# A change to a kernel

A Trainium2 kernel in Tile for eight cores. Each change is traced through the code before it is run; then its result is given, and at the end why.

## The inputs

From the reference program:

~~~python
kernel_name = 'mk_metaformer_d1_conv_nchw512_r2_ff7dfa'
~~~

The reference program's inputs, by name, type and shape, before any split over the cores:

~~~text
x: bfloat16 [4, 256, 32, 32]
L0_conv_gn_gamma: bfloat16 [256]
L0_conv_gn_beta: bfloat16 [256]
L0_conv_qkv_w: bfloat16 [768, 256, 16]
L0_conv_qkv_b: bfloat16 [768]
L0_conv_proj_w: bfloat16 [256, 256, 5]
L0_conv_proj_b: bfloat16 [256]
~~~

## The kernel

This version passes the check below. Parts that the changes do not touch are left out, as marked.

~~~python
from contextlib import ExitStack
from itertools import chain
import concourse.bass as bass
import concourse.tile as tile
from concourse import mybir
from concourse.libnrt import PhysicalAddress, logical_to_physical_core_id, get_dma_mask_from_physical
BF = mybir.dt.bfloat16
F32 = mybir.dt.float32
I32 = mybir.dt.int32
ALU = mybir.AluOpType
ACTF = mybir.ActivationFunctionType
AX = mybir.AxisListType
POOL = mybir.EngineType.Pool
PEE = mybir.EngineType.PE
ACTE = mybir.EngineType.Activation
DVEE = mybir.EngineType.DVE
SAFE = 262144.0
# ... lines 18 to 32 left out
def kernel(tc, ins, outs):
# ... lines 34 to 42 left out
    V, S, P, T, Y = nc.vector, nc.scalar, nc.gpsimd, nc.tensor, nc.sync
# ... lines 44 to 50 left out
    ):
# ... lines 52 to 67 left out
        for ct in range(2):
# ... lines 69 to 97 left out
        ident = cp.tile([128, 128], BF, name="ident")
# ... lines 99 to 114 left out
        Z, QK, KZ, VT, HB = [], [], [], [], []
# ... lines 116 to 127 left out
        lsel = cp.tile([128, 128], BF, name="lsel")
        for b in range(2):
# ... lines 130 to 133 left out
            vt = cp.tile([128, 8, 65], BF, name=f"vt{b}")
            VT.append(vt)
            HB.append([cp.tile([64, 516], BF, name=f"hb{b}{hf}") for hf in range(2)])
        hx = [[sp.tile([128, 2, 132], BF, name=f"hx{b}{hf}") for hf in range(2)] for b in range(2)]
        gath = sp.tile([128, 2, 2, 2, 8, 128], BF, name="gath")
        glate = sp.tile([24, 8, 128], BF, name="glate")
        for b in range(2):
            P.memset(QK[b][64:128, :].bitcast(I32), 0)
            P.memset(KZ[b][64:128, :].bitcast(I32), 0)
            P.memset(KZ[b][64:65, :].bitcast(I32), 0x3F803F80)
# ... lines 144 to 151 left out
        ci = cp.tile([128, 5, 16], I32, name="ci")
# ... lines 153 to 165 left out
        def clear():
            P.tensor_copy(out=qbf[:], in_=qb16[:])
            P.tensor_scalar(out=pb8[:], in0=pb16[:], scalar1=0.125, scalar2=None, op0=ALU.mult)
            P.memset(lsel[:], 0.0)
            P.memset(gath[:].rearrange("p b c t r f -> p (b c t r f)").bitcast(I32), 0)
            P.memset(glate[:].rearrange("p r f -> p (r f)").bitcast(I32), 0)
# ... lines 172 to 174 left out
        def wq_tr(ct, b1):
            ps = pp.tile([128, 8, 128], BF, name="wtr", tag="cv", bufs=4)
            for b0 in range(2):
                for j in range(4):
                    k = 4 * j + 2 * b1 + b0
                    T.transpose(ps[:, b0 * 4 + j, :], wn[:, ct * 128:(ct + 1) * 128, k], ident[:])
            return ps
        def wq_ev(ct, b1, ps, eng):
            dst = wqk[:, ct, 6 * b1:6 * b1 + 3:2].rearrange("p i j o -> p i (j o)")
            sv = ps[:].rearrange("p (i j) o -> p i (j o)", i=2)
            if eng is S:
                S.copy(out=dst, in_=sv)
            else:
                V.tensor_copy(out=dst, in_=sv)
# ... lines 189 to 192 left out
        def wq_comb_p(ct, o, a, c, E=P):
            w = wqk[:, ct].rearrange("p i j o -> p i (j o)")
            E.tensor_tensor(out=w[:, o], in0=w[:, a], in1=w[:, c], op=ALU.add)
        def weights_v():
            for b1 in range(2):
                ps = pp.tile([128, 8, 128], BF, name="wvt", tag="s", bufs=2)
                for b0 in range(2):
                    for sl in range(4):
                        j = (sl // 2) + 2 * (sl % 2)
                        k = 4 * j + 2 * b1 + b0
                        T.transpose(ps[:, b0 * 4 + sl, :], wvn[:, :, k], ident[:])
                for b0 in range(2):
                    i = 6 * b1 + 2 * b0
                    dst = wv[:, :, i].rearrange("p t j (h o) -> p t (j h) o", h=2)
                    sv = ps[:, b0 * 4:b0 * 4 + 4].rearrange("p s (t o) -> p t s o", t=2)
# ... lines 208 to 213 left out
        def weights_p():
            for ct in range(2):
                for k0 in (0, 4):
                    ks = list(range(k0, min(k0 + 4, 5)))
                    ps = pp.tile([128, 8, 128], BF, name="wpt", tag="s", bufs=2)
                    for i, k in enumerate(ks):
                        for ot in range(2):
                            T.transpose(ps[:, i * 2 + ot, :], pn[:, ot, ct * 128:(ct + 1) * 128, k], ident[:])
                    n = len(ks)
                    S.copy(out=pT[:, ct, k0:k0 + n, :].rearrange("p k o -> p (k o)"),
                           in_=ps[:, 0:2 * n].rearrange("p a o -> p (a o)"))
                    yield
        class Norm:
            def __init__(self, b):
                self.b, self.xs, self.z = b, x_sb[b], Z[b]
                self.co = co_t[b]
                self.xsq = kp.tile([128, 2, 1024], BF, name="xsq", tag="xsq", bufs=2)
                self.me = kp.tile([128, 8], F32, name="me", tag="me")
                self.var = kp.tile([128, 8], F32, name="var", tag="var")
                self.r = kp.tile([128, 8], F32, name="r", tag="r")
                self.nmr = kp.tile([128, 8], F32, name="nmr", tag="nmr")
                self.gs = kp.tile([128, 8, 4, 16], BF, name="gs", tag="gs")
                self.gm = kp.tile([32, 2], F32, name="gm", tag="gm")
                self.gv = kp.tile([32, 1], F32, name="gv", tag="gv")
                self.ad = kp.tile([128, 2, 2], F32, name="ad", tag="ad")
            def sq(self, ct, E):
                i, o = self.xs[:, ct], self.xsq[:, ct]
                if E is S:
                    S.activation(out=o, in_=i, func=ACTF.Square)
                else:
                    E.tensor_tensor(out=o, in0=i, in1=i, op=ALU.mult)
            def pss_mm(self, q):
                if q == 0:
                    self.pss = pp.tile([128, 2, 8], F32, name="pss", tag="av", bufs=1)
                sr = (self.xs, self.xsq)[q]
                for j in range(8):
                    for ct in range(2):
                        T.matmul(self.pss[:, q, j:j + 1], lhsT=sr[:, ct, j * 128:(j + 1) * 128], rhs=ones[:],
                                 start=ct == 0, stop=ct == 1)
            def pst_mm(self, q):
                if q == 0:
                    self.pst = pp.tile([128, 8, 4, 16], F32, name="pst", tag="ptr", bufs=1)
                sr = (self.xs, self.xsq)[q]
                for j in range(8):
                    for ct in range(2):
                        T.matmul(self.pst[:, j, 2 * q + ct, :], lhsT=sr[:, ct, j * 128:(j + 1) * 128], rhs=gind[:],
                                 start=True, stop=True)
            def sums(self):
                sm = kp.tile([128, 2, 8], F32, name="sm", tag="sm", bufs=1)
                V.tensor_reduce(out=sm[:].rearrange("p q j -> p j q"),
                                in_=self.pst[:].rearrange("p j (q t) g -> p j q (t g)", q=2), axis=AX.X, op=ALU.add)
                self.pss = sm
            def stat(self):
                me, var = self.me, self.var
                V.tensor_scalar(out=me[:], in0=self.pss[:, 0], scalar1=1.0 / 256, scalar2=None, op0=ALU.mult)
                V.tensor_tensor(out=var[:], in0=me[:], in1=me[:], op=ALU.mult)
                ex = kp.tile([128, 8], F32, name="ex", tag="ex")
                V.tensor_scalar(out=ex[:], in0=self.pss[:, 1], scalar1=1.0 / 256, scalar2=1e-6, op0=ALU.mult,
# ... lines 272 to 278 left out
            def co_a(self):
                V.scalar_tensor_tensor(out=self.co[:, :, 2], in0=self.me[:], scalar=-1.0, in1=self.r[:],
                                       op0=ALU.mult, op1=ALU.mult)
            def co_b(self):
                co, r, nmr = self.co, self.r, self.nmr
                V.scalar_tensor_tensor(out=nmr[:], in0=self.me[:], scalar=-1.0, in1=r[:], op0=ALU.mult, op1=ALU.mult)
                V.tensor_tensor(out=co[:, :, 5], in0=r[:], in1=r[:], op=ALU.mult)
                V.tensor_tensor(out=co[:, :, 3], in0=nmr[:], in1=nmr[:], op=ALU.mult)
                V.scalar_tensor_tensor(out=co[:, :, 1], in0=nmr[:], scalar=2.0, in1=r[:], op0=ALU.mult, op1=ALU.mult)
            def prb_mm(self, hf, q):
                if hf == 0 and q == 0:
                    self.rb = kp.tile([128, 2, 1024], BF, name="rb", tag="rb", bufs=1)
                    self.u = kp.tile([128, 2, 1024], BF, name="u", tag="u", bufs=1)
                cv = hf == 1 and self.b == 0
                prb = pp.tile([128, 512], F32, name="prb", tag="cv" if cv else "s", bufs=4 if cv else 2)
                for jj in range(4):
                    j = hf * 4 + jj
                    T.matmul(prb[:, jj * 128:(jj + 1) * 128],
                             lhsT=self.co[:, j, 2 * q:2 * q + 1].to_broadcast([128, 128]),
                             rhs=ident[:], start=True, stop=True)
                return prb
            def rb_ev(self, hf, q, prb, E):
                o = self.rb[:, q, hf * 512:(hf + 1) * 512]
# ... lines 302 to 305 left out
            def pg_mm(self):
                self.pg = pp.tile([32, 2], F32, name="pg", tag="av", bufs=1)
                n = 0
                for j in range(8):
                    for lhsT, c in ((self.gs[:, j, 0:2, :].rearrange("p t g -> p (t g)"), 0), (eights[:], 2),
                                    (self.gs[:, j, 2:4, :].rearrange("p t g -> p (t g)"), 4)):
                        T.matmul(self.pg[:], lhsT=lhsT, rhs=self.co[:, j, c:c + 2], start=n == 0, stop=n == 23)
                        n += 1
            def uh(self, hf, q):
                sl = slice(hf * 512, hf * 512 + 512)
                V.tensor_tensor(out=self.u[:, :, sl], in0=(self.u if q else self.xs)[:, :, sl],
                                in1=self.rb[:, q, sl].unsqueeze(1).to_broadcast([128, 2, 512]),
                                op=ALU.add if q else ALU.mult)
            def gm_a(self):
                V.tensor_scalar(out=self.gm[:, 0:1], in0=self.pg[:, 0:1], scalar1=1.0 / 8192, scalar2=None, op0=ALU.mult)
                V.tensor_scalar(out=self.gm[:, 1:2], in0=self.pg[:, 1:2], scalar1=1.0 / 8192, scalar2=1e-5, op0=ALU.mult,
                                op1=ALU.add)
            def gm_b(self):
                V.tensor_tensor(out=self.gv[:], in0=self.gm[:, 0:1], in1=self.gm[:, 0:1], op=ALU.mult)
# ... lines 325 to 327 left out
                S.activation(out=self.gm[:, 1:2], in_=self.gv[:], func=ACTF.Exp, scale=-0.5)
            def pe_mm(self):
                self.pe = pp.tile([128, 2, 2], F32, name="pe", tag="av", bufs=1)
                for ct in range(2):
                    T.matmul(self.pe[:, ct, :], lhsT=exp_g[:, ct * 128:(ct + 1) * 128], rhs=self.gm[:],
                             start=True, stop=True)
            def ad_op(self):
                ad, pe = self.ad, self.pe
                V.tensor_tensor(out=ad[:, 0], in0=pe[:, :, 1], in1=gbf[:, 0], op=ALU.mult)
                V.tensor_tensor(out=ad[:, 1], in0=pe[:, :, 0], in1=ad[:, 0], op=ALU.mult)
                V.tensor_tensor(out=ad[:, 1], in0=gbf[:, 1], in1=ad[:, 1], op=ALU.subtract)
            def zz(self, ct, E, a, n):
                uv = self.u[:, ct].rearrange("p (n f) -> p f n", f=4)
                sc, bi = self.ad[:, 0, ct:ct + 1], self.ad[:, 1, ct:ct + 1]
                if E is S:
                    S.activation(out=self.z[:, a:a + n, ct, 2:258], in_=uv[:, 1 + a:1 + a + n], func=ACTF.Identity,
                                 scale=sc, bias=bi)
                elif a == 3:
                    E.tensor_scalar(out=self.z[:, 3, ct, 1:257], in0=uv[:, 0], scalar1=sc, scalar2=bi,
                                    op0=ALU.mult, op1=ALU.add)
                else:
                    E.tensor_scalar(out=self.z[:, a, ct, 2:258], in0=uv[:, 1 + a], scalar1=sc, scalar2=bi,
                                    op0=ALU.mult, op1=ALU.add)
        G = {}
        def pre(b):
            z = Z[b]
            g = kp.tile([128, 9, 2, L], BF, name="g", tag="g")
            f = kp.tile([128, 2, 2, L], BF, name="f", tag="f", bufs=1)
            G[b] = [g[:, i] if i != 4 else z[:, 3] for i in range(9)]
            def sub(o, a, c):
                V.tensor_tensor(out=o, in0=a, in1=c, op=ALU.subtract)
            def sh(a):
# ... lines 360 to 367 stand in the diff
            yield
            sub(g[:, 1], z[:, 1], z[:, 3])
            yield
            sub(lo(g[:, 7]), sh(z[:, 1]), lo(z[:, 3]))
            yield
            sub(lo(g[:, 5]), sh(z[:, 0]), lo(z[:, 3]))
            sub(f[:, 1], z[:, 2], z[:, 1])
            yield
            sub(lo(g[:, 2]), lo(f[:, 1]), lo(g[:, 5]))
            sub(lo(g[:, 8]), sh(f[:, 1]), lo(g[:, 5]))
            yield
        def conv_qk(b):
            O = {}
            for i0 in (0, 1, 2):
                m1 = pp.tile([128, 256], F32, name="m1", tag="cv", bufs=4)
                mA = pp.tile([128, 2, 256], F32, name="mA", tag="cv", bufs=4)
                order = ((0, mA[:, 0]), (2, mA[:, 1]), (1, m1[:]))
                if b == 1 or i0 == 2:
                    order = (order[2], order[0], order[1])
                s1 = kp.tile([128, 256], F32, name="s1", tag="s1", bufs=2)
                for n1, (i1, dst) in enumerate(order):
                    i = 3 * i1 + i0
                    n = 0
                    for ct in range(2):
                        for j in range(4):
                            T.matmul(dst, lhsT=wqk[:, ct, i, j, :], rhs=G[b][i][:, ct, j:j + 256],
                                     start=n == 0, stop=n == 7)
                            n += 1
                    if i1 == 1:
                        if i0 == 1:
                            S.activation(out=s1[:], in_=m1[:], func=ACTF.Identity, bias=qbf[:, 0:1])
                        else:
                            S.copy(out=s1[:], in_=m1[:])
                    if n1 != 2:
                        yield
                o = kp.tile([128, 2, 256], F32, name=f"o{i0}", tag=f"o{i0}", bufs=1)
                V.tensor_tensor(out=o[:], in0=mA[:], in1=s1[:].unsqueeze(1).to_broadcast([128, 2, 256]), op=ALU.add)
                O[i0] = o
                if i0 != 0:
                    a0 = i0 - 1
                    for half, dstt, E in ((0, QK[b], V), (1, KZ[b], V)):
                        ps = slice(half * 64, half * 64 + 64)
                        dv = dstt[0:64, :].rearrange("p (n a c) -> p c a n", a=2, c=2)[:, a0]
                        E.tensor_tensor(out=dv, in0=O[2 * a0][ps], in1=O[1][ps], op=ALU.add)
                yield
        VAB = {}
        def conv_v(b):
            vab = kp.tile([128, 1032], BF, name="vab", tag="vab")
            VAB[b] = vab
            O = {}
            for i0 in (1, 0, 2):
                mt = {}
                for i1 in (1, 0, 2):
                    i = 3 * i1 + i0
                    mt[i1] = pp.tile([128, NV], F32, name=f"mv{i1}", tag="cv", bufs=4)
                    n = 0
                    for ct in range(2):
                        for j in range(2):
                            T.matmul(mt[i1][:], lhsT=wv[:, ct, i, j, :], rhs=G[b][i][:, ct, j:j + NV],
                                     start=n == 0, stop=n == 3)
                            n += 1
                    if i1 == 1:
                        s1 = kp.tile([128, NV], F32, name="s1v", tag="s1", bufs=2)
                        o = kp.tile([128, 2, NV], F32, name=f"ov{i0}", tag=f"o{i0}", bufs=1)
                        O[i0] = o
                        if i0 == 1:
                            S.activation(out=s1[:], in_=mt[1][:], func=ACTF.Identity, bias=qbf[:, 1:2])
                        else:
                            S.copy(out=s1[:], in_=mt[1][:])
                    else:
                        V.tensor_tensor(out=o[:, i1 // 2], in0=mt[i1][:], in1=s1[:], op=ALU.add)
                    if i1 != 2:
                        yield
                if i0 != 1:
                    a0 = 0 if i0 == 0 else 1
                    dv = vab[:].rearrange("p (n a c) -> p c a n", a=2, c=2)[:, a0]
                    V.tensor_tensor(out=dv, in0=o[:], in1=O[1][:], op=ALU.add)
                yield
# ... lines 446 to 452 stand in the diff
                i = a[:].rearrange("p (n a c) -> p c a n", a=2, c=2)[:, a0]
                if a0 == 0:
                    P.tensor_tensor(out=o, in0=i, in1=i, op=ALU.mult)
# ... lines 456 to 501 stand in the diff
                T.matmul(pv[:, s, :], lhsT=VAB[b][:, s * 128:s * 128 + 128], rhs=iab[:, 0], start=True, stop=False)
                T.matmul(pv[:, s, :], lhsT=VAB[b][:, s * 128 + 8:s * 128 + 136], rhs=iab[:, 1], start=False, stop=True)
            V.tensor_copy(out=VT[b][:, :, 0:64], in_=pv[:])
        PT = {}
        def scores(b, hf):
# ... lines 507 to 513 stand in the diff
                S.activation(out=pt[:, s, :], in_=ps[:], func=ACTF.Exp, scale=0.125)
                yield
        def attend(b, hf):
            pt = PT[b, hf]
            pa = pp.tile([128, 4, 65], F32, name="pa", tag="av", bufs=1)
            for t in range(4):
                for s in range(8):
                    T.matmul(pa[:, t, :], lhsT=pt[:, s, t * 128:(t + 1) * 128], rhs=VT[b][:, s, :],
                             start=s == 0, stop=s == 7)
                if t < 3:
                    yield
            rec = kp.tile([128, 4], F32, name="rec", tag="rec")
            V.reciprocal(out=rec[:], in_=pa[:, :, 64])
            ht = kp.tile([128, 4, 64], BF, name="ht", tag="ht")
            V.tensor_tensor(out=ht[:], in0=pa[:, :, 0:64], in1=rec[:].unsqueeze(2).to_broadcast([128, 4, 64]),
                            op=ALU.mult)
            yield
            ph = pp.tile([64, 512], BF, name="ph", tag="ptr", bufs=1)
            for t in range(4):
                T.transpose(ph[:, t * 128:(t + 1) * 128], ht[:, t, :], ident[:])
            V.tensor_copy(out=HB[b][hf][:, 2:514], in_=ph[:])
            if hf == 0:
                V.tensor_copy(out=HB[b][1][:, 0:2], in_=ph[:, 510:512])
            yield
        def extra(b):
            pe2 = pp.tile([128, 8, 2], F32, name="pe2", tag="ptr", bufs=1)
            for s in range(8):
                T.matmul(pe2[:, s, :], lhsT=KZ[b][:, s * 128:(s + 1) * 128], rhs=QK[b][:, 512:514], start=True, stop=True)
            pt2 = kp.tile([128, 8, 2], BF, name="pt2", tag="pt2", bufs=1)
            S.activation(out=pt2[:], in_=pe2[:], func=ACTF.Exp, scale=0.125)
            yield
            pa2 = pp.tile([2, 65], F32, name="pa2", tag="ptr", bufs=1)
            for s in range(8):
                T.matmul(pa2[:], lhsT=pt2[:, s, :], rhs=VT[b][:, s, :], start=s == 0, stop=s == 7)
            rec2 = kp.tile([2, 1], F32, name="rec2", tag="rec2", bufs=1)
            V.reciprocal(out=rec2[:], in_=pa2[:, 64:65])
            ht2 = kp.tile([2, 64], BF, name="ht2", tag="ht2", bufs=1)
            V.tensor_scalar(out=ht2[:], in0=pa2[:, 0:64], scalar1=rec2[:], scalar2=None, op0=ALU.mult)
            yield
            ph2 = pp.tile([64, 2], BF, name="ph2", tag="ptr", bufs=1)
            T.transpose(ph2[:], ht2[:], ident[0:2, 0:2])
# ... lines 555 to 557 left out
        def resid(b):
            res = kp.tile([128, 2, 256], F32, name="res", tag="res", bufs=1)
            rr = kp.tile([128, 2, 4], F32, name="rr", tag="rr")
            pxp = pp.tile([128, 2, 256], BF, name="pxp", tag=("ptr", "av")[b], bufs=1)
            px = kp.tile([128, 2, 256], BF, name="px", tag="px")
            for tt in range(2):
                for ct in range(2):
                    T.transpose(pxp[:, tt, ct * 128:(ct + 1) * 128], xq[:, ct, b, tt, :], ident[:])
            V.tensor_copy(out=px[:], in_=pxp[:])
            yield
            for tt in range(2):
                bs = kp.tile([128, 6], F32, name="bs", tag="bs")
                V.bn_stats(out=bs[:], in_=px[:, tt])
                V.bn_aggr(out=rr[:, tt, 0:2], in_=bs[:])
            S.activation(out=rr[:, :, 2], in_=rr[:, :, 1], func=ACTF.Ln, bias=eps_t[:, 1:2])
            S.activation(out=rr[:, :, 2], in_=rr[:, :, 2], func=ACTF.Exp, scale=-0.5)
            yield
            V.scalar_tensor_tensor(out=rr[:, :, 3], in0=rr[:, :, 0], scalar=-1.0, in1=rr[:, :, 2],
                                   op0=ALU.mult, op1=ALU.mult)
            V.tensor_scalar(out=rr[:, :, 2], in0=rr[:, :, 2], scalar1=1.0, scalar2=None, op0=ALU.add)
            for tt in range(2):
                V.tensor_scalar(out=res[:, tt], in0=px[:, tt], scalar1=rr[:, tt, 2:3], scalar2=rr[:, tt, 3:4],
                                op0=ALU.mult, op1=ALU.add)
            yield
            hl = kp.tile([128, 2, 2, 256], BF, name="hl", tag="hl")
            RES[b] = hl
            V.tensor_copy(out=hl[:, 0], in_=res[:])
            V.tensor_tensor(out=hl[:, 1], in0=res[:], in1=hl[:, 0], op=ALU.subtract)
            yield
        PO = {}
        GRP = [(0, (0,)), (0, (1,)), (1, (0,)), (1, (1,))]
        def proj(g):
            b, hfs = GRP[g]
            po = pp.tile([128, len(hfs), 256], F32, name="po", tag="cv", bufs=4)
            PO[g] = po
            for tt, hf in enumerate(hfs):
                T.matmul(po[:, tt, :], lhsT=eights[0:1, 0:1].to_broadcast([1, 128]), rhs=pb8[0:1, :], start=tt == 0,
                         stop=False, skip_group_check=True)
                for i in range(2):
                    T.matmul(po[:, tt, :], lhsT=ident[:], rhs=RES[b][:, i, hf, :], start=False, stop=False,
                             skip_group_check=True)
            yield
            for tt, hf in enumerate(hfs):
                n = 0
                for ct in range(2):
                    for k in range(5):
                        T.matmul(po[:, tt, :], lhsT=hx[b][hf][:, ct, k:k + 128], rhs=pT[:, ct, k, :],
# ... lines 605 to 608 left out
        def ffn(g):
# ... lines 610 to 612 left out
            def tl(shape, dt, name):
                return kp.tile(shape, dt, name=name, tag=name, bufs=2)
# ... lines 615 to 623 left out
            V.tensor_scalar(out=nn[:], in0=t[:, 0, 0:64], scalar1=mv[:, 0:1], scalar2=rr[:], op0=ALU.subtract,
                            op1=ALU.mult)
            V.scalar_tensor_tensor(out=nr[:, 1:2], in0=mv[:, 0:1], scalar=-1.0, in1=rr[:], op0=ALU.mult, op1=ALU.mult)
# ... lines 627 to 629 left out
            fl = tl([128, 2], I32, "fl")
            act = tl([128, 1], F32, "act")
            P.tensor_scalar(out=hp[:, 1:4:2], in0=nn[:, 39:41], scalar1=0.5, scalar2=None, op0=ALU.is_gt)
            P.tensor_scalar(out=hp[:, 0:1], in0=nn[:, 0:1], scalar1=0.5, scalar2=2.0, op0=ALU.is_gt, op1=ALU.mult)
            P.tensor_scalar(out=hp[:, 2:3], in0=hp[:, 3:4], scalar1=hp[:, 1:2], scalar2=None, op0=ALU.is_gt)
            P.tensor_scalar(out=fl[:], in0=hp[:, 1:3], scalar1=hp[:, 0:1], scalar2=7.5, op0=ALU.mult, op1=ALU.mult)
            P.tensor_scalar(out=act[:], in0=hp[:, 2:3], scalar1=hp[:, 1:2], scalar2=hp[:, 0:1], op0=ALU.add,
                            op1=ALU.mult)
            hm = tl([128, 3, 16], F32, "hm")
            w0 = nn[:, 32:48]
            V.scalar_tensor_tensor(out=hm[:], in0=bass.AP(w0.tensor, w0.offset, [w0.ap[0], [8, 3], [1, 16]]),
                                   scalar=0.5, in1=code[:], op0=ALU.is_gt, op1=ALU.mult)
            ix = tl([128, 3], I32, "ix")
            V.tensor_reduce(out=ix[:], in_=hm[:], axis=AX.X, op=ALU.max)
# ... lines 644 to 647 left out
            sh = tl([128, 3], I32, "sh")
# ... lines 649 to 653 left out
            ri = tl([128, 2], I32, "ri")
# ... lines 655 to 658 left out
            if split:
                dg = tl([128, 128], BF, "dg")
                S.activation(out=dg[:], in_=ident[:], func=ACTF.Copy, scale=act[:, 0:1])
            else:
                e = tl([128, 24], BF, "e")
                V.tensor_tensor(out=e[:], in0=eq[:, 0], in1=eq[:, 1], op=ALU.add)
                V.scalar_tensor_tensor(out=o16[:, 64:88], in0=e[:], scalar=act[:, 0:1], in1=rg[:], op0=ALU.mult,
# ... lines 666 to 670 left out
            pf = pp.tile([128, 2, 128], BF, name="pf", tag="ptr", bufs=1)
            for ct in range(2):
                T.transpose(pf[:, ct], o16[:, ct * 128:(ct + 1) * 128], ident[:])
# ... lines 674 to 677 left out
            pl = pp.tile([24, 128], F32, name="pl", tag="av", bufs=1)
            T.matmul(pl[:], lhsT=rg[:], rhs=ident[:], start=True, stop=False)
            T.matmul(pl[:], lhsT=eq[:, 0], rhs=dg[:], start=False, stop=False)
            T.matmul(pl[:], lhsT=eq[:, 1], rhs=dg[:], start=False, stop=True)
            V.tensor_copy(out=ol[:, 0], in_=pl[:])
            yield
        if True:
            def send_h(g):
                b, hfs = GRP[g]
                for arm in tc.SwitchCoreId([POOL]):
                    r = arm.logical % 8
                    h = r % 4
                    ps = _phys(arm, r)
                    tr, taken = [], 0
                    for hf in hfs:
                        for d in range(4):
                            pd = _phys(arm, r - h + d)
                            m = _pick(get_dma_mask_from_physical(ps, pd), taken, 4 // len(hfs))
                            taken |= m
                            pa = PhysicalAddress.from_phys(pd, node_id=arm.node_id_4)
                            dst = hx[b][hf][(h % 2) * 64:(h % 2) * 64 + 64, h // 2, :]
                            tr.append(bass.RemoteDMATransfer(
                                dma_engine_mask=m, src=HB[b][hf][:, d * 128:d * 128 + 132],
                                dst=bass.Dst(dst, rid=pa.rid, pnc=pa.pnc, write_sem=cc.sems[g].sem)))
                    cc.remote_dma_fused(tr)
                cc.wait_inc(cc.sems[g], 16, acquire=[hx[b][hf][:] for hf in hfs])
            def send_o(g, late):
                b, hfs = GRP[g]
                sem = cc.sems[4 + g + late]
                og = OG[g][late]
                for arm in tc.SwitchCoreId([POOL]):
                    r = arm.logical % 8
                    ps, pd = _phys(arm, r), _phys(arm, 0)
                    m = get_dma_mask_from_physical(ps, pd)
                    pa = PhysicalAddress.from_phys(pd, node_id=arm.node_id_4)
                    if late:
                        parts = [(og[:, tt], glate[:, r, :]) for tt, hf in enumerate(hfs)]
                    else:
                        parts = [(og[:, ct, tt], gath[:, b, ct, hf, r, :]) for ct in range(2) for tt, hf in enumerate(hfs)]
                    tr, taken = [], 0
                    for sr, dst in parts:
                        mm = _pick(m, taken, bin(m).count("1") // len(parts))
                        taken |= mm
                        tr.append(bass.RemoteDMATransfer(
                            dma_engine_mask=mm, src=sr,
                            dst=bass.Dst(dst, rid=pa.rid, pnc=pa.pnc, write_sem=sem.sem)))
                    cc.remote_dma_fused(tr)
                    if r == 0:
                        tot = sum(bin(get_dma_mask_from_physical(_phys(arm, s), pd)).count("1") for s in range(8))
                        cc.wait_inc(sem, tot, acquire=[glate[:]] if late else [gath[:, b, :, hf] for hf in hfs])
            def store(g, c0, c1, eng):
                b, hfs = GRP[g]
                for hf in hfs:
                    ov = out.rearrange("(a b) c h w -> b c a (h w)", a=2)[b, c0:c1, :, hf * 512:hf * 512 + 512]
                    if (c0, c1) == (64, 88):
                        sv = glate[:]
                    else:
                        sv = gath[c0 % 128:(c1 - 1) % 128 + 1, b, c0 // 128, hf]
                    eng.dma_start(out=ov, in_=sv.rearrange("p (a q) f -> p a (q f)", a=2))
            def run(g):
                for _ in g:
                    pass
            def step(g, n=1):
                for _ in range(n):
                    next(g, None)
            def warm(n):
                w = pp.tile([128, 512], F32, name="warm", tag="cv", bufs=4)
                for i in range(n):
                    T.matmul(w[:], lhsT=ident[:], rhs=x_sb[0][:, 0, 0:512], start=True, stop=True)
            A, B = Norm(0), Norm(1)
            p0, p1 = pre(0), pre(1)
            with tc.manual_schedule(engines={PEE, DVEE, ACTE, POOL}):
                A.sq(0, V)
                A.sq(1, V)
                A.pss_mm(0)
                A.pss_mm(1)
                A.pst_mm(0)
                A.pst_mm(1)
                A.stat()
                A.gs_ev()
                A.co_a()
                b00 = A.prb_mm(0, 0)
                b01 = A.prb_mm(0, 1)
                b10 = A.prb_mm(1, 0)
                b11 = A.prb_mm(1, 1)
                A.co_b()
                A.rb_ev(0, 0, b00, S)
                A.rb_ev(0, 1, b01, S)
                A.rb_ev(1, 0, b10, S)
                A.rb_ev(1, 1, b11, S)
                A.pg_mm()
                A.uh(0, 0)
                A.uh(0, 1)
                A.gm_a()
                A.gm_b()
                A.gm_c()
# ... lines 774 to 803 stand in the diff
                    wq_comb_p(1, o, a, c, V)
                run(p0)
                wq_comb_p(0, 5, 2, 8, V)
# ... lines 807 to 814 stand in the diff
                B.sums()
                B.gs_ev()
                B.stat()
                B.co_a()
                step(c0)
                step(wvg)
# ... lines 821 to 949 stand in the diff
                step(q3)
                run(f2)
                send_o(2, 0)
                store(2, 128, 256, Y)
                store(2, 0, 128, Y)
                run(q3)
                step(f3, 3)
                send_o(3, 0)
                store(3, 128, 256, Y)
                store(3, 0, 64, S)
                store(3, 88, 128, Y)
                run(f3)
                send_o(3, 1)
                store(3, 64, 88, S)
~~~

## The check

Each version is built for the chip and then run in the instruction-level simulator with its race detector on. The run must end, and the outputs must be finite and agree with the reference within bounds. A version can fail by a data race, a semaphore race, a deadlock, NaN or inf, wrong values, a read of memory that it has not written, or a refusal by the build. The simulator fills memory that was never written with NaN and refuses most reads of bytes that still belong to an earlier tile. Tile gives a tile its slot at its first write; tiles of one tag take their slots in the order in which the code first writes them, while other ready work may be reordered; a deadlock over slots is found when the kernel is built. The race detector takes semaphore waits and drains, with what follows from them, as order. Queue order serves between TensorE's matmuls and transposes, except in the row-tile case below; on another engine it does not order a compute instruction's write after an earlier compute instruction's read, whatever the distance. It also counts as data races, when nothing orders them, two engines on one PSUM bank and 32-partition quadrant, reads included; two matmuls from different row tiles of one tiling mode into one bank and quadrant; and two Pool instructions in which different Q7 cores both read or both write the same 16 partitions, the cores being counted from each operand's start partition. A wait on an engine's compute instruction covers its earlier compute instructions. Most reads of SBUF or PSUM bytes last written under another tensor's name are refused, padding included.

## Change 1, to the kernel above

~~~diff
--- before.py
+++ after.py
@@ -360,8 +360,8 @@
                 return a[:, :, 1:L]
             def lo(a):
                 return a[:, :, 0:L - 1]
+            sub(f[:, 0], z[:, 0], z[:, 1])
             sub(g[:, 3], z[:, 2], z[:, 3])
-            sub(f[:, 0], z[:, 0], z[:, 1])
             sub(g[:, 0], f[:, 0], g[:, 3])
             yield
             sub(lo(g[:, 6]), sh(f[:, 0]), lo(g[:, 3]))
@@ -446,7 +446,7 @@
         SQ = {}
         def squares(b, a0):
             if a0 == 0:
-                sq = kp.tile([128, 2, 1024], BF, name="sq", tag=("u", "rb")[b], bufs=1)
+                sq = kp.tile([128, 2, 1024], BF, name="sq", tag="xsq", bufs=2)
                 SQ[b] = sq
             for q, a in ((0, QK[b]), (1, KZ[b])):
                 o = SQ[b][:, q].rearrange("p (n a c) -> p c a n", a=2, c=2)[:, a0]
@@ -456,46 +456,42 @@
                 else:
                     S.activation(out=o, in_=i, func=ACTF.Square)
         mxn = cp.tile([128, 2, 2], BF, name="mxn")
-        flag = cp.tile([1, 1], I32, name="flag")
+        flags = [cp.tile([1, 1], I32, name=f"flag{b}") for b in range(2)]
         def bound1(b):
-            pn2 = pp.tile([128, 2, 8], F32, name="pn2", tag="av", bufs=1)
+            pn2 = pp.tile([128, 2, 8], F32, name="pn2", tag=("av", "ptr")[b], bufs=1)
             for q in range(2):
                 for j in range(8):
                     T.matmul(pn2[:, q, j:j + 1], lhsT=SQ[b][:, q, j * 128:(j + 1) * 128], rhs=ones[:],
                              start=True, stop=True)
             V.tensor_reduce(out=mxn[:, b], in_=pn2[:], axis=AX.X, op=ALU.max)
-        def bound2():
-            pr = pp.tile([1, 4, 128], F32, name="pr", tag="av", bufs=1)
-            for i in range(4):
-                T.matmul(pr[:, i, :], lhsT=mxn[:, i // 2, i % 2:i % 2 + 1], rhs=ident[:], start=True, stop=True)
-            m4 = kp.tile([1, 2, 2], F32, name="m4", tag="m4")
-            V.tensor_reduce(out=m4[:].rearrange("p a b -> p (a b)"), in_=pr[:], axis=AX.X, op=ALU.max)
-            m2 = kp.tile([1, 2], F32, name="m2", tag="m2")
-            V.tensor_tensor(out=m2[:], in0=m4[:, :, 0], in1=m4[:, :, 1], op=ALU.mult)
-            m1 = kp.tile([1, 1], F32, name="mm", tag="mm")
-            V.tensor_tensor(out=m1[:], in0=m2[:, 0:1], in1=m2[:, 1:2], op=ALU.max)
-            V.tensor_scalar(out=flag[:], in0=m1[:], scalar1=SAFE, scalar2=None, op0=ALU.is_gt)
-        def true_max():
-            f = nc.values_load(flag[0:1, 0:1], engines=[PEE, DVEE], min_val=0, max_val=1,
+        def bound2(b):
+            pr = pp.tile([1, 2, 128], F32, name="pr", tag=("av", "ptr")[b], bufs=1)
+            for i in range(2):
+                T.matmul(pr[:, i, :], lhsT=mxn[:, b, i:i + 1], rhs=ident[:], start=True, stop=True)
+            m4 = kp.tile([1, 2], F32, name="m4", tag="m4")
+            V.tensor_reduce(out=m4[:], in_=pr[:], axis=AX.X, op=ALU.max)
+            V.tensor_scalar(out=flags[b][:], in0=m4[:, 0:1], scalar1=m4[:, 1:2], scalar2=SAFE, op0=ALU.mult,
+                            op1=ALU.is_gt)
+        def true_max(b):
+            f = nc.values_load(flags[b][0:1, 0:1], engines=[PEE, DVEE], min_val=0, max_val=1,
                                skip_runtime_bounds_check_because="a comparison writes 0 or 1")
             with tc.If(f > 0):
-                for b in range(2):
-                    mh = kp.tile([128, 8, 2], F32, name="mh", tag="mh", bufs=1)
-                    for t in range(8):
-                        for h in range(2):
-                            ps = pp.tile([128, 512], F32, name="fs", tag="s", bufs=2)
-                            T.matmul(ps[:], lhsT=QK[b][:, t * 128:(t + 1) * 128], rhs=KZ[b][:, h * 512:(h + 1) * 512],
-                                     start=True, stop=True)
-                            V.tensor_reduce(out=mh[:, t, h:h + 1], in_=ps[:], axis=AX.X, op=ALU.max)
-                    mb = kp.tile([128, 8], BF, name="mb", tag="mb", bufs=1)
-                    V.tensor_reduce(out=mb[:], in_=mh[:], axis=AX.X, op=ALU.max)
+                mh = kp.tile([128, 8, 2], F32, name="mh", tag="mh", bufs=1)
+                for t in range(8):
                     for h in range(2):
-                        pm = pp.tile([128, 512], F32, name="pm", tag="s", bufs=2)
-                        for t in range(4):
-                            V.tensor_copy(out=lsel[:, 64:65], in_=mb[:, h * 4 + t:h * 4 + t + 1])
-                            T.matmul(pm[:, t * 128:(t + 1) * 128], lhsT=lsel[:], rhs=ident[:], start=True, stop=True)
-                        V.tensor_scalar(out=QK[b][64:65, h * 512:(h + 1) * 512], in0=pm[64:65, :], scalar1=-1.0,
-                                        scalar2=None, op0=ALU.mult)
+                        ps = pp.tile([128, 512], F32, name="fs", tag="s", bufs=2)
+                        T.matmul(ps[:], lhsT=QK[b][:, t * 128:(t + 1) * 128], rhs=KZ[b][:, h * 512:(h + 1) * 512],
+                                 start=True, stop=True)
+                        V.tensor_reduce(out=mh[:, t, h:h + 1], in_=ps[:], axis=AX.X, op=ALU.max)
+                mb = kp.tile([128, 8], BF, name="mb", tag="mb", bufs=1)
+                V.tensor_reduce(out=mb[:], in_=mh[:], axis=AX.X, op=ALU.max)
+                for h in range(2):
+                    pm = pp.tile([128, 512], F32, name="pm", tag="s", bufs=2)
+                    for t in range(4):
+                        V.tensor_copy(out=lsel[:, 64:65], in_=mb[:, h * 4 + t:h * 4 + t + 1])
+                        T.matmul(pm[:, t * 128:(t + 1) * 128], lhsT=lsel[:], rhs=ident[:], start=True, stop=True)
+                    V.tensor_scalar(out=QK[b][64:65, h * 512:(h + 1) * 512], in0=pm[64:65, :], scalar1=-1.0,
+                                    scalar2=None, op0=ALU.mult)
         def vtrans(b):
             pv = pp.tile([128, 8, 64], F32, name="pv", tag="ptr", bufs=1)
             for s in range(8):
@@ -507,7 +503,7 @@
             pt = kp.tile([128, 8, 512], BF, name="pt", tag="pt", bufs=3)
             PT[b, hf] = pt
             for s in range(8):
-                late = (b == 1 or hf == 1 and s > 4) and s % 2 == 1
+                late = b == 1 and s % 2 == 1
                 ps = pp.tile([128, 512], F32, name="sc", tag="cv" if late else "s", bufs=4 if late else 2)
                 T.matmul(ps[:], lhsT=KZ[b][:, s * 128:(s + 1) * 128], rhs=QK[b][:, hf * 512:(hf + 1) * 512],
                          start=True, stop=True)
@@ -774,30 +770,31 @@
                 A.uh(1, 0)
                 w00 = wq_tr(0, 0)
                 wq_ev(0, 0, w00, S)
+                A.pe_mm()
                 w10 = wq_tr(1, 0)
-                A.pe_mm()
                 A.uh(1, 1)
                 A.ad_op()
                 for ct in range(2):
-                    A.zz(ct, S, 0, 2)
+                    A.zz(ct, S, 0, 2 - ct)
                     A.zz(ct, P, 2, 1)
                     A.zz(ct, V, 3, 1)
+                A.zz(1, V, 1, 1)
                 w01 = wq_tr(0, 1)
                 w11 = wq_tr(1, 1)
-                wq_ev(1, 0, w10, V)
+                wq_ev(1, 0, w10, S)
                 wq_ev(0, 1, w01, S)
-                wq_ev(1, 1, w11, S)
                 B.sq(0, P)
                 step(p0)
                 warm(2)
+                wq_ev(1, 1, w11, V)
                 B.sq(1, S)
                 clear()
                 step(p0)
+                wq_comb_p(0, 3, 0, 6, V)
+                wq_comb_p(1, 3, 0, 6, V)
+                step(p0)
                 wq_comb_p(0, 1, 0, 2, V)
                 wq_comb_p(1, 1, 0, 2, V)
-                step(p0)
-                wq_comb_p(0, 3, 0, 6, V)
-                wq_comb_p(1, 3, 0, 6, V)
                 step(p0)
                 for o, a, c in ((7, 6, 8), (4, 1, 7)):
                     wq_comb_p(0, o, a, c, V)
@@ -807,8 +804,10 @@
                 wq_comb_p(1, 5, 2, 8, V)
             with tc.manual_schedule(engines={PEE}), ExitStack() as stack:
                 wvg = weights_v()
+                wpg = weights_p()
                 c0, c1 = conv_qk(0), conv_qk(1)
                 v0, v1 = conv_v(0), conv_v(1)
+                r0, r1 = resid(0), resid(1)
                 step(c0, 3)
                 B.pst_mm(0)
                 B.pst_mm(1)
@@ -821,129 +820,138 @@
                 step(c0)
                 step(wvg)
                 step(c0)
+                squares(0, 0)
+                step(c0)
                 bb = [B.prb_mm(0, 0), B.prb_mm(0, 1)]
                 B.rb_ev(0, 0, bb[0], S)
                 B.rb_ev(0, 1, bb[1], S)
                 B.co_b()
                 B.uh(0, 0)
                 B.uh(0, 1)
+                run(wvg)
                 step(c0)
-                step(wvg)
                 bb = [B.prb_mm(1, 0), B.prb_mm(1, 1)]
                 B.rb_ev(1, 0, bb[0], S)
                 B.rb_ev(1, 1, bb[1], S)
+                B.pg_mm()
                 step(c0)
-                B.pg_mm()
                 B.gm_a()
                 B.gm_b()
                 B.gm_c()
+                squares(0, 1)
                 B.uh(1, 0)
                 B.uh(1, 1)
+                run(c0)
                 cc = stack.enter_context(tc.collective(replica_groups=[list(range(8))], sems=9,
                                                        shared_outs=[t[:] for t in (*hx[0], *hx[1], gath, glate)]))
-                run(c0)
                 step(v0, 2)
                 B.pe_mm()
                 B.ad_op()
                 for ct in range(2):
                     B.zz(ct, S, 0, 3)
                     B.zz(ct, V, 3, 1)
-                step(p1, 4)
+                step(v0, 2)
+                bound1(0)
+                step(p1, 2)
+                step(v0, 2)
+                bound2(0)
+                step(p1, 2)
                 run(v0)
+                step(wpg, 2)
                 run(p1)
-                wpg = weights_p()
-                r0, r1 = resid(0), resid(1)
-                squares(0, 0)
-                squares(0, 1)
-                step(c1, 3)
-                step(wpg)
                 step(c1)
-                step(wpg)
+                vtrans(0)
                 step(c1)
-                run(wpg)
-                step(c1)
-                squares(1, 0)
-                step(c1, 2)
-                run(c1)
-                squares(1, 1)
-                bound1(0)
-                step(v1, 2)
-                bound1(1)
-                step(v1)
-                bound2()
-                step(v1, 2)
-                vtrans(0)
-                true_max()
+                true_max(0)
                 bg = chain(scores(0, 0), scores(0, 1), scores(1, 0), scores(1, 1))
                 a0, a1, a2, a3 = attend(0, 0), attend(0, 1), attend(1, 0), attend(1, 1)
                 ex0, ex1 = extra(0), extra(1)
                 f0, f1, f2, f3 = ffn(0), ffn(1), ffn(2), ffn(3)
                 q0, q1, q2, q3 = proj(0), proj(1), proj(2), proj(3)
-                step(r0)
-                step(r1)
+                for i in range(4):
+                    step(bg, 2)
+                    step(c1)
+                    if i < 2:
+                        step(wpg)
+                    step(r0)
+                squares(1, 0)
                 step(bg, 2)
-                for i in range(7):
-                    if i < 5:
-                        step(v1)
-                    step(bg, 1 + i % 2)
-                    step(r0 if i < 3 else r1)
-                    if i in (2, 4, 6):
-                        step(ex0)
-                step(bg)
+                step(c1)
+                step(ex0)
+                step(bg, 2)
+                step(a0)
+                step(c1)
+                step(ex0)
+                step(bg, 2)
                 step(a0, 2)
-                step(bg)
-                step(a0, 2)
-                step(bg)
-                vtrans(1)
-                step(bg)
+                run(c1)
+                squares(1, 1)
+                step(ex0)
+                step(bg, 2)
+                step(a0)
+                step(v1)
                 run(a0)
                 send_h(0)
-                step(bg)
+                step(v1)
+                step(r1, 4)
+                step(a1)
+                bound1(1)
+                step(v1, 2)
+                step(a1)
+                bound2(1)
+                step(v1)
                 step(a1, 2)
-                step(bg)
-                step(a1, 2)
-                step(bg, 2)
-                step(ex1)
+                step(v1)
                 run(a1)
                 send_h(1)
+                true_max(1)
+                step(bg, 2)
+                step(v1)
+                step(bg)
+                step(v1)
+                step(bg, 2)
+                run(v1)
                 step(bg)
                 step(q0)
+                vtrans(1)
+                step(bg, 2)
+                step(q0)
                 step(ex1)
-                step(bg, 2)
-                run(ex1)
-                step(q0)
+                step(bg)
+                run(q0)
+                step(ex1)
                 step(bg)
                 step(a2)
-                run(q0)
+                run(ex1)
+                step(bg)
+                step(q1)
+                step(a2)
+                step(bg)
+                step(q1)
+                step(a2)
                 step(bg)
                 step(a2)
-                step(q1)
+                step(f0, 2)
                 step(bg)
-                step(a2)
-                step(q1)
-                step(bg)
-                step(a2)
                 run(q1)
-                step(bg)
                 run(a2)
                 send_h(2)
-                run(bg)
-                step(f0, 2)
-                step(q2)
-                step(a3, 2)
+                step(bg)
                 run(f0)
                 send_o(0, 0)
                 store(0, 128, 256, Y)
                 store(0, 0, 128, Y)
+                run(bg)
                 step(a3, 2)
+                step(q2)
                 step(f1, 2)
-                run(a3)
-                send_h(3)
-                step(q2)
+                step(a3, 2)
                 run(f1)
                 send_o(1, 0)
                 store(1, 128, 256, Y)
                 store(1, 0, 128, Y)
+                run(a3)
+                send_h(3)
                 run(q2)
                 step(q3)
                 step(f2, 2)
~~~

### Trace

1. Hunks, in order:
 - `pre`: `sub(f[:, 0], ...)` goes ahead of `sub(g[:, 3], ...)`.
 - `squares`: `sq` moves from tags `u`/`rb` to `xsq`, `bufs=2`.
 - `flag` becomes `flags[b]`. `bound1`, `bound2` and `true_max` work per batch; PSUM tag `av` for b=0, `ptr` for b=1; `m4` shrinks to [1,2].
 - `scores`: `late` (tag `cv`) only for b=1 and odd s.
 - First schedule: `A.pe_mm` earlier; one `zz` piece moved from S to V; `wq_ev` engines swapped; the `wq_comb_p` order changed.
 - Second schedule: `wpg`, `r0`, `r1` created early; squares, bounds, attends, sends and ffn steps interleaved anew; `cc` entered after `run(c0)`.

2. `pre`. `f[:, 0]` reads z[0] and z[1]; `g[:, 3]` reads z[2] and z[3]; `g[:, 0]` reads both results. The two swapped lines do not feed each other. For `p1`, `f` (one slot) is freed by p0's last V read of `f[:, 1]`, which waits on nothing of p1.

3. Is z fully written after the `zz` change? ct=0: S with a=0, n=2 writes planes 0 and 1. ct=1: S with n=1 writes plane 0, and `A.zz(1, V, 1, 1)` writes plane 1 from `uv[:, 2]`, the source S used for that plane. P writes plane 2 and V plane 3 for both. All eight pieces are present before the first `step(p0)`.

4. Weights. `wq_ev(ct, 0)` gives w[0], w[2]; `wq_ev(ct, 1)` gives w[6], w[8]. `wq_comb_p(ct, 3, 0, 6)` now comes first; its last producer, `wq_ev(1, 1, w11, V)`, stands earlier, after `warm(2)`. Then 1=0+2, then 7=6+8 and 4=1+7, then 5. Every operand precedes its use.
 cv slots: b10, b11, w00, w10 fill four. w01 and w11 take b10 and b11 after `rb_ev`; `warm` can take w00's after `wq_ev(0, 0)`. All four engines are in code order and each release precedes the reuse in code. No cycle.

5. `xsq` with two slots now carries four tiles. First writes: A.xsq, B.xsq, sq(0), sq(1). sq(0) needs A.xsq's readers finished: `A.pss_mm(1)` and `A.pst_mm(1)`, long before. sq(1) needs B.xsq's reader, `B.pst_mm(1)`, also earlier. The size [128,2,1024] BF is unchanged, so there is no space growth.

6. Does `squares(0, 0)` read QK too early? `conv_qk` yields three times per i0; c=0 columns are written in step 6 and c=1 columns in step 9. c0 steps: `step(c0, 3)` gives 3, then 4, 5, 6, and `squares(0, 0)` follows. Then 7, 8 and 9, and only then `squares(0, 1)`. Both are in time.
 For c1: 1, 2, then four in the loop gives 6, then `squares(1, 0)`; 7, 8, `run(c1)`, `squares(1, 1)`. Also in time. The two halves of `sq` cover all 1024 columns, so `bound1` reads no unwritten byte.

7. `bound2(b)`. `pr` is [1,2,128] F32 (1 KiB, one bank). `tensor_reduce` to `m4[:]` [1,2] matches. `tensor_scalar` with an F32 [1,1] pointer `scalar1`, immediate `scalar2=SAFE` and an I32 output has the form of `fl` in `ffn`, with a product and a comparison. `mxn[:, b]` is written by `bound1(b)` first; `flags[b]` is written before its `values_load`. Each flag now tests only its own batch, and the row it guards is `QK[b][64:65]`. Subtracting a row maximum does not change a softmax.

8. Does any score of b=1 run before `true_max(1)`? bg counts one per score: loop 8, then 10, 12, 14, 16, and `true_max(1)` comes after 16. Steps 17 and 18 are `scores(1, 0)`. `ex1` is also later. For b=0, `true_max(0)` precedes `step(bg, 2)` and `ex0`. Inside the If, `fs` and `pm` use tag `s`, whose earlier holders outside the Ifs (`wvt`, `wpt`, `prb`, `sc`) are freed by S without later PE work.

9. `av` (one slot) under the fixed PE order:
 - B.pg, B.pe, pn2(0), pr(0): each has its V reader before the next.
 - a0's `pa`: steps 1, 3, 4; the reader V is in step 4.
 - r1's `pxp`: `step(r1, 4)` stands after `run(a0)` and before the first `step(a1)`.
 - a1's `pa` is held over `bound1(1)` and `bound2(1)`. Would they block? They use `ptr` for b=1, so no.
 - a2 and a3 follow. f1's first two steps fall between a3's steps 2 and 3. The printed `pl` on `av` sits at the end of `ffn`, with `dg` from the split branch, and only group 3 has a late send. In the original order `run(f0)` came while a3's `pa` was held. Lines 610–612 and 615–623 are left out; no printed line shows an `av` tile there.

10. `ptr` (one slot): B.pst, pv(0), r0's `pxp`, then `pe2`, `pa2`, `ph2` of ex0, a0's `ph`, pn2(1), pr(1), a1's `ph`, pv(1), ex1's tiles, a2's `ph`, `pf` of f0 and f1, a3's `ph`, `pf` of f2 and f3. In the printed bodies each except `B.pst`, `ph2` and `pf` is evacuated by V or S in the step that writes it; `B.pst` is read by `B.sums()` and `B.gs_ev()`, called right after, and `pf`'s evacuation is in left-out lines 674–677. No tile of this tag waits on a later PE instruction.

11. Shared SBUF tags `o0`–`o2` (one slot) and `s1`: c0 finishes by `run(c0)` before v0; `run(v0)` precedes the first `step(c1)`; `run(c1)` precedes the first `step(v1)`. The four convolutions stay sequential on these tags. v1 steps: 1, 2, 4, 5, 6, 7, 8, `run`; then `vtrans(1)`.

12. `cv` (four slots): po0 lives from bg 22 until f0, po1 until f1. Late scores rotate in the remaining two and are freed by S alone. po2 comes after `run(f0)`; po3 after `run(f1)`. No more than two `po` are held together with scores in flight.

13. Data before use: a0 starts at bg 12 (needs 8), a1 after 16 (needs 16), a2 at 26 (needs 24), a3 after `run(bg)`. `pt` has three slots; the fourth tile is first written at bg 25, after `run(a0)`. ex0 has three steps before `send_h(0)`, ex1 before `send_h(2)`. r0 and r1 get four steps each, so `RES` is set before `proj`. wpg gets 2+2 of its four steps before q0.

14. Cross-core order: `send_o(1, 0)` now precedes `send_h(3)`. Core 0 may wait on Pool for every core's f1; f1 needs hx of group 1 only, delivered by `send_h(1)`. q2's first step touches no hx, and `run(q2)` needs `send_h(2)`, sent earlier. No cycle. Semaphore indices and increments are untouched. `true_max(1)` now follows two sends, but its If names only PE and DVE, while the sends and their waits are for Pool.

15. Weighing. No fault was found. The riskiest new access is `pn2`/`pr` of b=1 while a1 holds `av`; `tag=("av", "ptr")[b]` closes it. Next is `scores(1, 0)` against the row written by `true_max(1)`, closed by the count of exactly 16. Residual risk lies in the left-out ffn lines and in the If after remote sends. The forecast is a pass.

Verdict before the run: it passes the check (chance of passing: 83 in 100).

### Result

The version passed the check.

## Why change 1 passed

A near version deadlocked:

~~~text
concourse.bass_interp.DeadlockException: Deadlock detected!
Tile pn2_1760 (needed by I-1761, InstMatmult from kernel.py::464) is waiting for a slot of tag 'av' of pool 'ps' (bufs=1); all of that tag's slots are held by pa_1751.
If the tiles on a line above must be live at the same time, raise bufs= for their tag or give some of them another tag.
Core 0, ins I-1762, InstMatmult from kernel.py::464 deadlocked waiting for instruction I-1761, InstMatmult from kernel.py::464 to start in instruction I-1762
Core 0, ins I-1763, InstMatmult from kernel.py::464 deadlocked waiting for instruction I-1762, InstMatmult from kernel.py::464 to start in instruction I-1763
[cut]
~~~

From that version to this one:

~~~diff
--- before.py
+++ after.py
@@ -459,5 +459,5 @@
         flags = [cp.tile([1, 1], I32, name=f"flag{b}") for b in range(2)]
         def bound1(b):
-            pn2 = pp.tile([128, 2, 8], F32, name="pn2", tag="av", bufs=1)
+            pn2 = pp.tile([128, 2, 8], F32, name="pn2", tag=("av", "ptr")[b], bufs=1)
             for q in range(2):
                 for j in range(8):
@@ -466,5 +466,5 @@
             V.tensor_reduce(out=mxn[:, b], in_=pn2[:], axis=AX.X, op=ALU.max)
         def bound2(b):
-            pr = pp.tile([1, 2, 128], F32, name="pr", tag="av", bufs=1)
+            pr = pp.tile([1, 2, 128], F32, name="pr", tag=("av", "ptr")[b], bufs=1)
             for i in range(2):
                 T.matmul(pr[:, i, :], lhsT=mxn[:, b, i:i + 1], rhs=ident[:], start=True, stop=True)
~~~

The weak place is `bound1(1)` and `bound2(1)`, which now run while the second attend's `pa` is live. `pa` takes the only `av` slot at its t=0 matmuls, in the first `step(a1)`. The slot is freed after V reads `pa` for `rec` and `ht`, in the fourth step, once t=1 to 3 have run. The TensorE is in the manual schedule, so `bound1(1)` and `bound2(1)`, written after the first and second steps, come ahead of the later `pa` matmuls.

The near version had `tag="av"` in both functions. Its message shows the rule: `pn2_1760` waits for a slot of `av` with `bufs=1`, held by `pa_1751` (likely a1's, from the code order). `pr` on `av` would meet the same hold; not run.

`tag=("av", "ptr")[b]` sends b=1 to `ptr`. Its previous holder, a0's `ph`, is copied out by V within `run(a0)`. `pn2` and `pr` are each reduced by V, and a1's `ph` is first written later, in `run(a1)`. For b=0, `av` stays safe because no `pa` exists yet. In the kernel before the change both bounds came before every attend, so `av` served both batches.

On a chip. No chip run of this version is shown, and a pass in the simulator leaves that open.

The trace in hindsight. The forecast was right. Step 9 decided it: `pa` of a1 is held over both bounds, and b=1 uses `ptr`; step 10 closes the `ptr` order. The near version's message confirms that hold.

Step 14 is false in "Core 0 may wait on Pool for every core's f1" and "the sends and their waits are for Pool": `cc.wait_inc` as called executes nothing and holds no engine; later accesses to the `acquire=` buffers wait. Its finding of no cycle stands. The recounted step, slot and score numbers agree with the code.

Steps 9 and 10 rested on left-out lines, in `ffn` and for the evacuation of `ph2`. The pass settles, for the simulator, the doubts about those lines and, for the path that ran, about the If after remote sends.

To carry over. When work on a one-slot tag is moved between the steps of a generator, list which step first writes and which last reads each tile of that tag. On a fixed TensorE order, a tile that the TensorE first writes between those two, while the holder still needs later TensorE work, needs a cure, such as another tag whose last holder is already drained, a raised `bufs=`, or a place outside that interval.
